# A change to a kernel

A Trainium2 kernel in raw Bass. Each change is traced through the code before it is run; then its result is given, and at the end why.

## The inputs

The reference program's inputs, by name, type and shape:

~~~text
x: float32 [6250, 256]
src: int32 [200000]
dst: int32 [200000]
L0_gnn_W: float32 [256, 256]
L0_gnn_b: float32 [256]
L0_mix_Wqkv: float32 [768, 256]
L0_mix_ln1_g: float32 [256]
L0_mix_ln1_b: float32 [256]
L0_mix_W1: float32 [256, 256]
L0_mix_b1: float32 [256]
L0_mix_W2: float32 [256, 256]
L0_mix_b2: float32 [256]
L0_mix_ln2_g: float32 [256]
L0_mix_ln2_b: float32 [256]
L0_ffn_gate_w: float32 [256, 8]
L0_ffn_gate_b: float32 [8]
L0_ffn_w1: float32 [8, 256, 1024]
L0_ffn_b1: float32 [8, 1024]
L0_ffn_w2: float32 [8, 1024, 256]
L0_ffn_b2: float32 [8, 256]
~~~

## The kernel

This version passes the check below. Parts that the changes do not touch are left out, as marked.

~~~python
from contextlib import ExitStack
import concourse.bass as bass
from concourse import mybir
ACT = mybir.ActivationFunctionType
ALU = mybir.AluOpType
AX = mybir.AxisListType
F32 = mybir.dt.float32
F32R = mybir.dt.float32r
F16 = mybir.dt.float16
I32 = mybir.dt.int32
U32 = mybir.dt.uint32
I16 = mybir.dt.int16
P = 128
D = 256
NEXP = 8
HID = 1024
ROW = 64
RING = 16
EB = 8
# ... lines 20 to 25 stand in the diff
    chunks = -(-int(per_tile + 4 * per_tile ** 0.5) // P)
# ... lines 27 to 30 left out
class Streams:
# ... lines 32 to 45 left out
    def wait(self, eng, *tokens):
        seen = self.waited.setdefault(eng, {})
        for token in tokens:
            if token is None or seen.get(token[0], 0) >= token[1]:
                continue
            seen[token[0]] = token[1]
            self.at[eng] = max(self.at[eng], self.end.get(token, 0.0) + LAT)
            self.prog[eng].append(lambda x, s=self.sems[token[0]], v=token[1]: x.wait_ge(s, v))
    def do(self, eng, fn, *tokens, us=None):
        self.wait(eng, *tokens)
        self.prog[eng].append(fn)
        self.at[eng] += us or USUAL[eng]
    def op(self, eng, fn, *tokens, us=None):
        self.wait(eng, *tokens)
        self.count[eng] = self.count.get(eng, 0) + 1
        self.prog[eng].append(lambda x, s=self.sems[eng]: fn(x).then_inc(s, 1))
        self.at[eng] += us or USUAL[eng]
        self.end[eng, self.count[eng]] = self.at[eng]
        return eng, self.count[eng]
    def dma(self, eng, name, fn, *tokens, us=0.5):
        self.wait(eng, *tokens)
        self.count[name] = self.count.get(name, 0) + 16
        self.prog[eng].append(lambda x, s=self.sems[name]: fn(x).then_inc(s, 16))
        self.at[eng] += 1.04 if eng == "pool" else USUAL[eng]
        self.at["queues"] = max(self.at["queues"], self.at[eng]) + us
        self.end[name, self.count[name]] = self.at["queues"] + 1.8
        return name, self.count[name]
    def last(self, name):
        return (name, self.count[name]) if self.count.get(name) else None
# ... lines 75 to 82 left out
        self.done = set()
    def add(self, key, make, cond=lambda: True):
        self.items.append((key, cond, make))
# ... lines 86 to 107 left out
def interleave(S, threads, until=lambda: False):
    while not until():
        ready = [(t - th.bonus, n) for n, th in enumerate(threads) for t in (th.start(S),) if t is not None]
# ... lines 111 to 114 left out
class Rounds(Streams):
# ... lines 116 to 119 left out
    def cut(self):
        for e, c in self.cuts.items():
            c.append(len(self.prog[e]))
    def wait(self, eng, *tokens):
        seen = self.waited.setdefault((eng, None), {})
        here = self.waited.setdefault((eng, self.tag), {})
        for token in tokens:
            if token is None or max(seen.get(token[0], 0), here.get(token[0], 0)) >= token[1]:
                continue
            here[token[0]] = token[1]
            self.prog[eng].append((self.tag, lambda x, s=self.sems[token[0]], v=token[1]: x.wait_ge(s, v), None, 0))
    def do(self, eng, fn, *tokens):
        self.wait(eng, *tokens)
        self.prog[eng].append((self.tag, fn, None, 0))
# ... lines 134 to 139 left out
    def op(self, eng, fn, *tokens):
        return self.signalling(eng, eng, 1, fn, tokens)
    def dma(self, eng, name, fn, *tokens):
        return self.signalling(eng, name, 16, fn, tokens)
    def play(self, eng, x, nc, counts, needs):
# ... lines 145 to 147 left out
        counts = counts(x) if counts else None
# ... lines 149 to 164 left out
        parts = []
# ... lines 166 to 171 left out
        for part, tags in parts:
            tags = sorted(tags)
            assert len({t[0] for t in tags}) < 2 and len(tags) < 3
            if not tags:
# ... lines 176 to 192 stand in the diff
def build(nc, dims, xp, eds, srcf, dstf, blast, gnn_w, gnn_b, wqkvt, ln1_g, ln1_b, w1t, b1, w2t, b2,
          ln2_g, ln2_b, gate_w, gate_b, fw1, fb1, fw2, fb2, out):
    N, E, NT, NP, RW, CAP = (dims[k] for k in ("N", "E", "NT", "NP", "RW", "CAP"))
    NCH, ND = dims["NCH"], dims["ND"]
    NBE = -(-NCH // EB)
    NPAIR = -(-NT // 2)
    NROW = P * RW
    EC = RW * ROW
    NSLOT = -(-CAP // P)
# ... lines 202 to 207 stand in the diff
    KEYS = NSLOT * NEXP
    tab = nc.dram_tensor("tab", [NP, 2 * D], F16).ap()
    d16 = nc.dram_tensor("d16", [NROW, ROW], I16).ap()
    near = nc.dram_tensor("near", [NROW, 2, 2, ROW], F16).ap()
    xr = nc.dram_tensor("xr", [NP, 2 * D], F32).ap()
    acc = nc.dram_tensor("acc", [NP, D], F32).ap()
    qd = nc.dram_tensor("qd", [NPAIR, P, 2, D], F32).ap()
    turns = sorted([((k + 1) / ND, 0) for k in range(ND)] + [((k + 1) / (NPAIR - ND), 1) for k in range(NPAIR - ND)])
    GD = [g for g, (_, kind) in enumerate(turns) if kind == 0]
    GG = [g for g, (_, kind) in enumerate(turns) if kind == 1]
# ... lines 218 to 220 left out
    GROUPS = list(zip(cuts, cuts[1:] + [NPAIR]))
    MB = 3
    GW = 2 * max(b - a for a, b in GROUPS)
# ... lines 224 to 230 left out
    DT = [t for g in GD for t in pair(g)]
    GT = [t for g in GG for t in pair(g)]
    outer = ExitStack()
    with outer:
        def sbo(name, shape, dt):
            return outer.enter_context(nc.sbuf_tensor(name, shape, dt))
        ident = sbo("ident", [P, P], F32)
# ... lines 238 to 241 left out
        logits = sbo("logits", [P, NT, NEXP], F32)
        base = sbo("base", [P, NEXP], F32)
# ... lines 244 to 262 stand in the diff
            ctxr = ExitStack()
# ... lines 264 to 287 left out
            wgt = {n: [sb(f"{n}{s}", [P, 2, D], F32R) for s in "hl"] for n in ("w1", "w2")}
# ... lines 289 to 300 left out
            kve = [sb(f"kve{s}", [P, 2, 132], F32R) for s in "hl"]
# ... lines 302 to 320 left out
            def wk(alloc, name, n, dt=F32):
                return [alloc(f"{name}{i}", [P, 2, D], dt) for i in range(n)]
# ... lines 323 to 342 left out
            worst = sa("worst", [1, 2], F32)
# ... lines 344 to 353 stand in the diff
            pick = sa("pick", [64, P], F32)
# ... lines 355 to 358 left out
            def dve_rsqrt(S, v, y, t, tok):
# ... lines 360 to 362 left out
                for _ in range(3):
                    tok = S.op("dve", lambda x: x.tensor_tensor(t, y, y, ALU.mult), tok, us=0.1)
                    tok = S.op("dve", lambda x: x.scalar_tensor_tensor(t, t, -0.5, v, ALU.mult, ALU.mult), tok, us=0.1)
                    tok = S.op("dve", lambda x: x.scalar_tensor_tensor(y, t, 1.5, y, ALU.add, ALU.mult), tok, us=0.1)
                return tok
            def split_late(S, hi, lo, src, key, *tok):
                yield "act", *tok
                a = S.op("act", lambda x: x.activation(hi, src, ACT.Copy), *tok, us=0.5)
                yield "dve", a
                free[key] = S.op("dve", lambda x: x.tensor_tensor(lo, src, hi.bitcast(F32), ALU.subtract), a, *tok, us=0.6)
# ... lines 373 to 375 left out
            def matmuls(S, jobs, *tok, us=None):
                for n, (o, l, r, s, e) in enumerate(jobs):
                    fn = lambda x, o=o, l=l, r=r, s=s, e=e: x.matmul(o, l, r, start=s, stop=e)
                    if n + 1 < len(jobs):
                        S.do("pe", fn, *tok, us=us)
                    else:
                        return S.op("pe", fn, *tok, us=us)
            def three(o, lhs, rhs):
                todo = [(l[a], r[b]) for l, r in zip(lhs, rhs) for a, b in ((0, 0), (0, 1), (1, 0))]
                return [(o, l, r, i == 0, i + 1 == len(todo)) for i, (l, r) in enumerate(todo)]
            def transposes(S, jobs, eye, *tok):
                for n, (o, i) in enumerate(jobs):
                    fn = lambda x, o=o, i=i: x.transpose(o, i, eye[:, :])
                    if n + 1 < len(jobs):
                        S.do("pe", fn, *tok)
                    else:
                        return S.op("pe", fn, *tok)
# ... lines 393 to 456 left out
            t_dst = S.dma("sp", "dst", lambda x: x.dma_start(dstw, bass.AP(dstf.tensor, 0, [[EC, P], [1, EC + 1]])), us=3.0)
            for g in range(3, min(5, NPAIR)):
                load_x(g)
            t_src = S.dma("sp", "src", lambda x: x.dma_start(srcs, bass.AP(srcf.tensor, 0, [[EC, P], [1, EC + ROW]])), us=3.0)
# ... lines 461 to 672 left out
                c = free["qp"] = S.op("dve", lambda x: x.scalar_tensor_tensor(
                    qe, qe, 1.0, qp[:, :, 0:n], ALU.min, ALU.add), c, us=0.6)
# ... lines 675 to 684 left out
                t_kf[g] = free["kp"] = S.op("dve", lambda x: x.scalar_tensor_tensor(
                    ke, ke, 1.0, kp[:, 0:nj, :], ALU.min, ALU.add), d, us=0.6)
# ... lines 687 to 748 left out
            def counts():
                for t in range(NT):
                    yield "dve", emitted(t_row, t)
                    count(t)
# ... lines 753 to 827 left out
            for e in ("act", "sp", "pe", "pool", "dve"):
                S.wait(e, free["kv"], *[S.last(n) for n in ("dve", "act", "pool", "pe", "near", "d16", "q0", "q1", "tab")])
# ... lines 830 to 835 left out
            def weight(name, shape, dt):
                nonlocal offset
                size = 4 * shape[1] * shape[2] if shape else 0
                place[name] = offset, offset + size
                offset += size
                return sw(name, shape, dt)
# ... lines 842 to 846 left out
            halfw = lambda k, s, i: weight(f"w{k + 1}{'hl'[s]}{i}", [P, 2, HID] if k == 0 else [P, HID // P, D], F32R)
# ... lines 848 to 857 stand in the diff
            ews[0][0] = [halfw(0, s, 0) for s in range(2)]
# ... lines 859 to 864 left out
            codes = sb("codes", [P, 2, GW], F32)
# ... lines 866 to 868 left out
            msk = sb("msk", [P, 2, 2, ROW], F16)
# ... lines 870 to 887 stand in the diff
                return lambda x: x.scalar_tensor_tensor(out, in0, scalar, in1, op0, op1, accum_out=lnb["bsm"][which][:, j:j + 1])
            def layernorm(S, src, dst, junk, n, which, tok, *late):
                sm, mn, sq, ve, rs, nm = (lnb[k][which] for k in ("bsm", "bmn", "bsq", "bve", "brs", "bnm"))
# ... lines 891 to 935 left out
                    d = free["BT"] = S.op("dve", lambda x, j=j: x.tensor_tensor(
                        xh[:, j, :].rearrange("p (h m n) -> p h m n", h=2, m=4),
                        tv[:, :, 0:P].rearrange("p h (m n) -> p h m n", m=4),
                        rden[:, j, :, :].unsqueeze(3).to_broadcast([P, 2, 4, 32]), ALU.mult), c, free.get(("xh", g % 2)), us=0.34)
# ... lines 940 to 946 left out
                did["xl", g] = t_xl = S.op("dve", lambda x: x.tensor_tensor(
                    xl[:, 0:nj, :], xb[:, 0:nj, :], bc["ln2_b"][:, :].unsqueeze(1).to_broadcast([P, nj, D]), ALU.add), t_x, t_bc, free.get(("xl", g % 2)), us=0.6)
# ... lines 949 to 1000 left out
            def closing(S, g, did, agg, key, t_agg):
# ... lines 1002 to 1032 left out
                for j in range(nj):
                    jobs += [(BW[:, j * 8:(j + 1) * 8], vb[:, c2, j * P:(j + 1) * P], gw[:, c2, :], c2 == 0, c2 == 1) for c2 in range(2)]
# ... lines 1035 to 1041 stand in the diff
                w = hi - lo
                lg = logits[:, lo:hi, :]
                ht, of, h16 = hot[:, 0:w, :], offs[:, 0:w, :], hot16[:, 0:w, :]
                c = {n: v[:, 0:w] for n, v in col.items()}
                slot, part, code = posi[:, 0, 0:w], posi[:, 1:3, 0:w], codes[:, :, 0:w]
# ... lines 1047 to 1059 left out
                yield "dve", a
# ... lines 1061 to 1066 stand in the diff
                yield "act", t_s
# ... lines 1068 to 1111 left out
                a = free["route"] = t_ev[k2] = dv(lambda x: x.tensor_tensor(fl(meta[:, :, :]), fl(meta[:, :, :]), bk2[:, 0:2 * KEYS], ALU.add), last, us=0.2)
                if hi == NT:
# ... lines 1114 to 1127 stand in the diff
                    raw.append(load_expert(S, k, 0, over(n)))
                for k in range(2):
                    for h in range(4):
                        src, hi, lo = (v[:, :, :].rearrange("p a b -> p (a b)")[:, h * 2 * D:(h + 1) * 2 * D] for v in (ewr[k], *ews[0][k]))
                        yield "act", raw[k], *wants(f"w{k + 1}h0")
                        a = S.op("act", lambda x, hi=hi, src=src: x.activation(hi, src, ACT.Copy), raw[k], over(f"w{k + 1}h0"), us=0.5)
                        yield "dve", a, *wants(f"w{k + 1}l0")
# ... lines 1135 to 1143 stand in the diff
                      for i in range(2)]
                for g in range(NPAIR):
                    buf = tb[(g // 2) % 2][:, g % 2]
                    for j, t in enumerate(pair(g)):
                        a = S.op("dve", lambda x, buf=buf, j=j, t=t: x.tensor_scalar(
                            buf[:, j, 0:D], hw[:, t, :], dup[:, t:t + 1], None, ALU.mult), tok, used.get(g - 4))
                        a = S.op("dve", lambda x, buf=buf, j=j, t=t: x.scalar_tensor_tensor(
# ... lines 1151 to 1156 stand in the diff
                did = {}
                batches = [(i, min(i + NB, 64)) for i in range(0, 64, NB)]
                nbatch = len(batches)
# ... lines 1160 to 1280 left out
                def chunks(g):
# ... lines 1282 to 1290 left out
                    for j, t in enumerate(ts):
                        m = GT.index(t)
                        for k in range(NCH):
# ... lines 1294 to 1296 left out
                            for h in range(2):
# ... lines 1298 to 1301 left out
                                if h == 1:
                                    t_put[i] = S.op("pe", fn)
# ... lines 1304 to 1310 stand in the diff
                ends = sorted(range(NPAIR), key=lambda g: (min(g, NPAIR - 2), g in GD))
# ... lines 1312 to 1333 left out
                def over(name):
                    lo, hi = place[name]
                    toks = [t_dense.get(k, False) for k in range(max(ND - 2, 0), ND)
                            if lo < (XB, XB // 2)[k % 2] and hi > (XB // 2, 0)[k % 2]]
                    if hi > XB and lo < XB + TB:
                        toks += [t_rows.get((ND - 1, min(NT - 1, (XB + TB - lo - 1) // (4 * D))), False)] if ND else []
# ... lines 1340 to 1347 stand in the diff
                z = xrb[0]
# ... lines 1349 to 1351 left out
                t_src = S.dma("sp", "src", lambda x: x.dma_start(srcs, bass.AP(srcf.tensor, 0, [[EC, P], [1, EC + ROW]])))
                t_dst = S.dma("sp", "dst", lambda x: x.dma_start(dstw, bass.AP(dstf.tensor, 0, [[EC, P], [1, EC + 1]])))
                S.wait("dve", t_src, t_dst)
                S.op("dve", lambda x: x.tensor_scalar(lo7, dsts, 127, None, ALU.bitwise_and))
                a = S.op("dve", lambda x: x.tensor_scalar(hi7, dsts, 7, None, ALU.arith_shift_right))
                S.wait("dve", a)
# ... lines 1358 to 1362 left out
                def deg_dve(x):
                    with x.Fori(0, EC) as i:
                        x.wait_ge(hand["go"], 1)
                        x.sem_clear(hand["go"])
                        x.tensor_copy(dcol[:, 0:1], lo7[:, bass.ds(i, 1)])
                        x.tensor_copy(hcol[:, 0:1], hi7[:, bass.ds(i, 1)]).then_inc(hand["col"], 1)
                        x.wait_ge(hand["col"], 1)
                        x.sem_clear(hand["col"])
                        x.tensor_scalar(o1, iota16[:, :], dcol[:, 0:1], None, ALU.is_equal)
                        x.tensor_scalar(o2, iota16[:, :], hcol[:, 0:1], None, ALU.is_equal).then_inc(hand["eq"], 1)
                def deg_pe(x):
                    x.sem_inc(hand["go"], 1)
                    with x.Fori(0, EC):
                        x.wait_ge(hand["eq"], 1)
                        x.sem_clear(hand["eq"])
# ... lines 1378 to 1404 left out
                    x.sem_clear(hand["row"])
# ... lines 1406 to 1413 left out
                        x.tensor_copy(wide, dc.to_broadcast([P, P])).then_inc(hand["col"], 1)
# ... lines 1415 to 1420 left out
                        x.sem_inc(hand["idxp"], 1)
                        x.sem_inc(hand["eq"], 1)
# ... lines 1423 to 1425 left out
                        x.tensor_tensor(new, new, bank[7][:, D:2 * D], ALU.add).then_inc(hand["put"], 1)
# ... lines 1427 to 1433 left out
                def agg_pool(x):
                    x.sem_inc(hand["go"], 1)
                    with x.Fori(0, EC) as i:
# ... lines 1437 to 1444 left out
                        x.sem_inc(hand["go"], 1)
# ... lines 1446 to 1449 left out
                S.wait("dve", t_acc)
                S.wait("pe", t_acc)
                did = {}
                used = {}
                for g in range(NPAIR):
# ... lines 1455 to 1460 left out
                    drain(attend(S, g, did))
                    drain(mixer(S, g, did))
                    drain(closing(S, g, did, rings[:, g % 2].rearrange("p j c -> p (j c)"), "ag", a))
                    used[g] = free["ag"]
                    for lo, hi in GROUPS:
                        if g + 1 == hi:
                            drain(route(S, pair(lo)[0], pair(hi - 1)[-1] + 1, lambda: None, lambda: (0, MM0), {}))
                drain(first_expert(S, lambda name: used[NPAIR - 1]))
# ... lines 1469 to 1472 left out
            free.update(start)
# ... lines 1474 to 1481 stand in the diff
                S.play(e, x)
                which = x.value_load(flag[0:1, 0:1], min_val=0, max_val=1)
                with nc.If(which != 0):
# ... lines 1485 to 1501 stand in the diff
            return ctx.enter_context(nc.sbuf_tensor(name, shape, dt))
        names = (["sp", "pool", "act", "dve", "pe", "w1", "w2"]
                 + [f"rb{i}" for i in range(RB)] + [f"ob{i}" for i in range(2 * OB)])
# ... lines 1505 to 1525 stand in the diff
            e, u = UNITS[i]
            for j, b in enumerate(of(u)):
                k = slot(i) + j
                t_rb[i, j] = S.dma("pool", f"rb{k}", lambda x, k=k, key=e * NSLOT + b: x.indirect_dma_start(
# ... lines 1530 to 1539 stand in the diff
                S.do("pe", lambda x, o=o, s=s: x.transpose(o, s, ident[:, :]))
            a = S.op("pe", lambda x: x.transpose(jobs[-1][0], jobs[-1][1], ident[:, :]))
            tv = tp[:, :].rearrange("p (c n) -> p c n", c=2)[:, :, 0:n * P]
            xh, xl = (v[i % (NEAR + 1)][:, :, 0:n * P] for v in xs)
            a = S.op("act", lambda x: x.activation(xh, tv, ACT.Copy), a, free.get(("xs", i % (NEAR + 1))))
            t_xs[i] = free["tp", i % 2] = S.op("dve", lambda x: x.tensor_tensor(xl, tv, xh.bitcast(F32), ALU.subtract), a, free.get(("xs", i % (NEAR + 1))))
            S.tag = None
        def products(todo, *tok):
            S.wait("pe", *tok)
            for o, l, r, first, last in todo[:-1]:
                S.do("pe", lambda x, o=o, l=l, r=r, first=first, last=last: x.matmul(o, l, r, start=first, stop=last))
            o, l, r, first, last = todo[-1]
            return S.op("pe", lambda x: x.matmul(o, l, r, start=first, stop=last))
# ... lines 1553 to 1559 stand in the diff
                          (c, a, b) == (0, 0, 0), (c, a, b) == (1, 1, 0)) for c in range(2) for a, b in ((0, 0), (0, 1), (1, 0))]
# ... lines 1561 to 1569 left out
            t_h[i, q] = free["hf", q % HB] = S.op("dve", lambda x: x.tensor_tensor(hl, f, hh.bitcast(F32), ALU.subtract), a)
            S.tag = None
        def output(i, q):
            e, u = UNITS[i]
            n = len(of(u))
# ... lines 1575 to 1581 stand in the diff
                a = products(todo, t_h[i, q], t_ws.get((e, 1)), free.get(("y", i % 2)) if q == 0 else None)
# ... lines 1583 to 1605 stand in the diff
                bounds_check=N - 1, oob_is_err=False), t_out[i]) for j, b in enumerate(bl)]
        def weights(e):
            for k in range(2):
# ... lines 1609 to 1615 stand in the diff
                        ewr[k][:, :, :], (fw1, fw2)[k][e + 1].rearrange("(c p) f -> p c f", p=P)), t_ws[e, k])
        def steps(gen, n):
            for _ in range(n):
# ... lines 1619 to 1656 stand in the diff
                    lead(e, x)
# ... lines 1658 to 1668 left out
    dims = shapes(n, e)
# ... lines 1670 to 1687 left out
        fw2=c(g["L0_ffn_w2"]), fb2=c(g["L0_ffn_b2"]))
# ... lines 1689 to 1692 left out
    dims, arrays = layout(inputs)
# ... lines 1694 to 1696 left out
    build(nc, dims, out=out, **args)
    r = run_bass_kernel_spmd(nc, [arrays], core_ids=[0])
    return r.results[0]["out"]
~~~

## The check

Each version is built for the chip and then run in the instruction-level simulator with its race detector on. The run must end, and the outputs must be finite and agree with the reference within bounds. A version can fail by a data race, a semaphore race, a deadlock, NaN or inf, wrong values, a read of memory that it has not written, or a refusal by the build. The simulator fills memory that was never written with NaN and refuses most reads of bytes that still belong to an earlier tile. The race detector takes semaphore waits and drains, with what follows from them, as order. Queue order serves between TensorE's matmuls and transposes, except in the row-tile case below; on another engine it does not order a compute instruction's write after an earlier compute instruction's read, whatever the distance. It also counts as data races, when nothing orders them, two engines on one PSUM bank and 32-partition quadrant, reads included; two matmuls from different row tiles of one tiling mode into one bank and quadrant; and two Pool instructions in which different Q7 cores both read or both write the same 16 partitions, the cores being counted from each operand's start partition. A wait on an engine's compute instruction covers its earlier compute instructions. Most reads of SBUF or PSUM bytes last written under another tensor's name are refused, padding included.

## Change 1, to the kernel above

~~~diff
--- before.py
+++ after.py
@@ -20,6 +20,8 @@
 DENSE = 64
 TSCALE = 2048.0
 PAD_SLOTS = 1 << 20
+NEARLY = 2
+NHF = 4
 def shapes(n, e):
     nt = -(-n // P)
     per_tile = e * P / n
@@ -176,17 +178,17 @@
                 emit(part, ())
                 continue
             n, least = needs(tags[-1])
-            with nc.If(counts[n] >= least):
+            with nc.If(counts(n) >= least):
                 emit(part, ())
             with nc.Else():
                 emit(part if len(tags) == 1 else (), tags)
             if len(tags) == 2:
                 assert needs(tags[0]) == (n, least - 1)
-                with nc.If(counts[n] == least - 1):
+                with nc.If(counts(n) == least - 1):
                     emit(part, tags[1:])
                 with nc.Else():
                     pass
-                with nc.If(counts[n] < least - 1):
+                with nc.If(counts(n) < least - 1):
                     emit(part, tags)
                 with nc.Else():
                     pass
@@ -202,6 +204,7 @@
     VLAST = N - (NT - 1) * P
     NRE = NT + NT % 2
     KB = min(5, 256 // NT)
+    HC = HID // P
     NB = 2 * KB
     XR = 9
     assert 0 < VLAST < P and NSLOT <= 8
@@ -244,19 +247,24 @@
         meta = sbo("meta", [P, 2, KEYS], F32)
         mprob, mtok = meta[:, 0, :], meta[:, 1, :]
         token = sbo("token", [P, KEYS], U32)
-        blocks = sbo("blocks", [1, NEXP], I32)
+        state = sbo("state", [1, 3, 2, NEXP // 2 + 1], I32)
+        blocks, weigh = state[:, 0], state[:, 1].bitcast(F32)
+        words, wordf = state[:, 2, :, 0], state[:, 2, :, 1].bitcast(F32)
+        etok = sbo("etok", [P, 2 * NEARLY], U32)
+        xs = [[sbo(f"xs{s}{i}", [P, 2, D], F32R) for i in range(NEARLY)] for s in "hl"]
+        hf = sbo("hf", [P, NHF, 2, D], F32)
         cnt = sbo("cnt", [1, NEXP], F32)
         bank = [outer.enter_context(nc.psum_tensor(f"bank{i}", [P, 512], F32)) for i in range(8)]
         names = ["sp", "pool", "act", "dve", "pe"]
         dmas = (["blast", "dst", "dst1", "src", "srcg", "w", "bc", "d16", "near", "out", "accz"]
                 + [f"x{i}" for i in range(XR)] + [f"row{i}" for i in range(8)]
-                + [f"ring{i}" for i in range(RING)] + [f"ed{i}" for i in range(2)] + ["tab", "ew1", "ew2", "eb"]
+                + [f"ring{i}" for i in range(RING)] + [f"ed{i}" for i in range(2)] + ["tab", "ew1", "ew2", "eb", "eb1"] + [f"sx{i}" for i in range(2 * NEARLY)]
                 + [f"tw{i}" for i in range(3)] + [f"nb{i}" for i in range(3)]
                 + [f"xb{i}" for i in range(2)]
                 + [f"q{i}" for i in range(2)] + [f"xr{i}" for i in range(2)] + [f"ag{i}" for i in range(2)])
         sems = {n: outer.enter_context(nc.semaphore(f"s_{n}")) for n in names + dmas}
         hand = {n: outer.enter_context(nc.semaphore(f"g_{n}"))
-                for n in ("go", "col", "row", "idxp", "eq", "sum", "new", "tab", "acc", "put", "done", "join")}
+                for n in ("go", "col", "row", "idxp", "eq", "sum", "new", "tab", "acc", "put", "done", "join", "ready", "counted")}
         with ExitStack() as ctx:
             def sb(name, shape, dt):
                 return ctx.enter_context(nc.sbuf_tensor(name, shape, dt))
@@ -344,10 +352,10 @@
             st = sa("st", [P, 4, 6], F32)
             vex = sa("vex", [P, NT], F32)
             xbuf = sa("xbuf", [P, XR, 2, D], F32)
-            xT = [wk(sa, f"xT{s}", 2, F32R) for s in "hl"]
+            xT = xs
             gT = [v[0] for v in xT]
-            qp, kp = (wk(sa, n, 1)[0] for n in ("qp", "kp"))
-            kf = wk(sa, "kf", 2)
+            qp, kp = hf[:, 0], hf[:, 1]
+            kf = [hf[:, 2 + i] for i in range(2)]
             qf = wk(sa, "qf", 2)
             gst = wk(sa, "gst", 1)[0]
             lbs = gst[0:64]
@@ -848,10 +856,10 @@
             XB, TB = 4 * NT * D, 2 * scr
             ews[1][0] = [halfw(0, s, 1) for s in range(2)]
             b2s = weight("b2s", [P, NEXP, D], F32)
-            b1s = weight("b1s", [P, NEXP, HID // P], F32)
             pad(XB // 2)
             ewr = [weight("w1raw", [P, 2, HID], F32), weight("w2raw", [P, HID // P, D], F32)]
             ews[0][1][0] = halfw(1, 0, 0)
+            b1s = weight("b1s", [P, NEXP, HID // P], F32)
             pad(XB)
             ews[1][1] = [halfw(1, s, 1) for s in range(2)]
             ews[0][1][1] = halfw(1, 1, 0)
@@ -870,18 +878,20 @@
             mrg = sb("mrg", [P, 2, 2, ROW], F16)
             lst = sb("lst", [P, 2, 2, 2, ROW], F16)
             sel2 = sb("sel2", [P, 2, 2, ROW, 2], F16)
-            ohs = sb("ohs", [P, 2, NB, P], F16)
-            ohr = sb("ohr", [P, 2, NB, 2 * NT], F16)
-            ring = sb("ring", [P, RING, 2 * D], F16)
             ohe = sb("ohe", [P, 2, EB, P], F16)
             edb = sb("edb", [P, 2, NCH, 2], I32)
             dl2 = sb("dl2", [P, 2, NCH, 2], F16)
-            split = [wk(sb, f"spl{s}", 2, F32R) for s in "hl"]
+            split = xs
             xlb, mix, xhb = wk(sb, "xlb", 2), wk(sb, "mix", 3), wk(sb, "xhb", 2)
-            qb, xbb, xnb, x1b, vb, gel = (wk(sb, n, 1)[0] for n in ("qb", "xbb", "xnb", "x1b", "vb", "gel"))
+            xnb, vb = (wk(sb, n, 1)[0] for n in ("xnb", "vb"))
+            qb, xbb, x1b, gel = (hf[:, i] for i in range(4))
             xrb = [sb(f"xrb{i}", [P, 2, 2 * D], F32) for i in range(2)]
             lnb = {n: [sb(f"{n}{i}", [P, 2, k] if k else [P, 2], F32) for i in range(3)]
                    for n, k in (("bsm", 0), ("bmn", 0), ("bsq", 0), ("bve", 0), ("brs", 0), ("bnm", 0))}
+            ring = sb("ring", [P, RING, 2 * D], F16)
+            ohb = sb("ohb", [P, max(4 * NB * (P // 2 + NT), 8 * D * NEARLY)], F16)
+            ohs = ohb[:, 0:2 * NB * P].rearrange("p (k b n) -> p k b n", k=2, b=NB)
+            ohr = ohb[:, 2 * NB * P:4 * NB * (P // 2 + NT)].rearrange("p (k b n) -> p k b n", k=2, b=NB)
             rings = ring[:, 0:8, :].rearrange("p a b -> p (a b)").bitcast(F32).rearrange("p (k j c) -> p k j c", k=4, j=2)
             MM0, MM1, AG0, AG1, AG2, BT, BH, BW = bank
             def summed(out, in0, scalar, in1, op0, op1, j, which):
@@ -1035,7 +1045,7 @@
                 yield "pe", b
                 b = free["vb"] = matmuls(S, jobs, b, t_bc, us=0.217)
                 yield "dve", b
-                free["BW"] = free["logits"] = S.op("dve", lambda x: x.tensor_tensor(
+                did["BW", g] = free["BW"] = free["logits"] = S.op("dve", lambda x: x.tensor_tensor(
                     logits[:, ts[0]:ts[-1] + 1, :], BW[:, 0:nj * 8].rearrange("p (j e) -> p j e", j=nj),
                     gbc[:, :].unsqueeze(1).to_broadcast([P, nj, NEXP]), ALU.add), b, us=0.1)
             def route(S, lo, hi, bank_free, next_bank, t_ev):
@@ -1061,6 +1071,11 @@
                 a = dv(lambda x: x.tensor_reduce(c["b"], ht, AX.X, ALU.max), a)
                 yield "dve", a
                 a = dv(lambda x: x.tensor_tensor(h16, ht, wide(c["b"]), ALU.is_equal), a)
+                if lo == 0:
+                    for k in range(NEXP // 2 + 1):
+                        t_w = dv(lambda x, k=k: x.memset(weigh[:, :, k], float(16 ** k)), us=0.08)
+                    yield "dve", t_w
+                    S.wait("dve", t_w)
                 if hi == NT:
                     yield "dve", a
                     a = dv(lambda x: x.tensor_scalar(hot16[:, w - 1, :], hot16[:, w - 1, :], valid[:, 0:1], None, ALU.mult), a, us=0.08)
@@ -1114,14 +1129,25 @@
                     yield "dve", a
                     dv(lambda x: x.tensor_copy(token[:, :], mtok), a)
                     a = dv(lambda x: x.tensor_tensor(cnt[:, :], base[0:1, :], limit[0:1, :], ALU.subtract), a, us=0.08)
+                    S.do("dve", lambda x: x.sem_inc(hand["ready"], 1), a)
                     yield "dve", a
-                    a = dv(lambda x: x.tensor_scalar(blocks[:, :], cnt[:, :], float(CAP + P - 1), None, ALU.add), a, us=0.08)
+                    bl = blocks[:, :, 0:NEXP // 2]
+                    a = dv(lambda x: x.tensor_scalar(bl, cnt[:, :].rearrange("p (a b) -> p a b", a=2), float(CAP + P - 1), None, ALU.add), a, us=0.08)
                     yield "dve", a
-                    dv(lambda x: x.tensor_scalar(blocks[:, :], blocks[:, :], 7, None, ALU.arith_shift_right), a, us=0.08)
+                    a = dv(lambda x: x.tensor_scalar(bl, bl, 7, None, ALU.arith_shift_right), a, us=0.08)
+                    yield "dve", a
+                    a = dv(lambda x: x.scalar_tensor_tensor(weigh, blocks, float(NSLOT), weigh, ALU.min, ALU.mult), a, free.get("again"), us=0.08)
+                    yield "dve", a
+                    a = dv(lambda x: x.tensor_reduce(wordf, weigh, AX.X, ALU.add), a, us=0.08)
+                    yield "dve", a
+                    a = dv(lambda x: x.tensor_copy(words, wordf), a, us=0.08)
+                    S.do("dve", lambda x: x.sem_inc(hand["counted"], 1), a)
             def load_expert(S, k, e, *tok):
                 return S.dma("sp", f"ew{k + 1}", lambda x: x.dma_start(ewr[k][:, :, :], (fw1, fw2)[k][e].rearrange("(c p) f -> p c f", p=P)), *tok, us=4.5)
             def first_expert(S, over):
                 wants = lambda *names: [lambda n=n: over(n) for n in names]
+                yield "sp", *wants("b1s")
+                free["b1s"] = S.dma("sp", "eb1", lambda x: x.dma_start(b1s[:, :, :], fb1.rearrange("e (c p) -> p e c", p=P), allow_slow_non_contiguous=True), over("b1s"), us=0.1)
                 raw = []
                 for k, n in enumerate(("w1raw", "w2raw")):
                     yield "sp", *wants(n)
@@ -1135,9 +1161,9 @@
                         b = S.op("dve", lambda x, hi=hi, lo=lo, src=src: x.tensor_tensor(lo, src, hi.bitcast(F32), ALU.subtract), a,
                                  over(f"w{k + 1}l0"), us=0.6)
                     load_expert(S, k, 1, b)
-                yield "sp", *wants("b1s", "b2s")
+                    free["split", k] = b
+                yield "sp", *wants("b2s")
                 S.dma("sp", "eb", lambda x: x.dma_start(b2s[:, :, :], fb2.rearrange("(a e) d -> a e d", a=1).partition_broadcast(P)), over("b2s"))
-                S.dma("sp", "eb", lambda x: x.dma_start(b1s[:, :, :], fb1.rearrange("e (c p) -> p e c", p=P), allow_slow_non_contiguous=True), over("b1s"))
             def table_again(S, tok):
                 used = {}
                 tb = [xrb[i][:, :, :].rearrange("p a b -> p (a b)").bitcast(F16).rearrange("p (k j c) -> p k j c", k=2, j=2)
@@ -1151,6 +1177,8 @@
                             buf[:, j, D:2 * D], hw[:, t, :], dup[:, t:t + 1], buf[:, j, 0:D], ALU.mult, ALU.subtract), a)
                     used[g] = S.dma("sp", f"tw{g % 3}", lambda x, buf=buf, g=g: x.dma_start(rows(tab, g), buf[:, 0:len(pair(g)), :]), a, used.get(g - 3))
                 return [used[g] for g in range(NPAIR - 3, NPAIR)]
+            def again(S):
+                free["again"] = S.op("pool", lambda x: x.iota(blocks[:, :, NEXP // 2], [[0, 2]], base=1, channel_multiplier=0))
             def fast(S):
                 t_adj, t_nb, t_sel, t_used, t_dense = {}, {}, {}, {}, {}
                 t_mm, t_ev, t_oh, t_rows = {}, {}, {}, {}
@@ -1304,7 +1332,74 @@
                                 else:
                                     S.do("pe", fn, t_ring[m, k], t_ohe[m, k // EB])
                     t_sum[g] = t_put[number[GT.index(ts[-1]), NCH - 1]]
-                th = {n: Thread(b) for n, b in (("close", 0.01), ("second", 0.03), ("first", 0.01), ("sum", 0.01), ("fetch", 0.32),
+                def choose():
+                    n = min(2 * NEARLY, NSLOT)
+                    v = codes[:, 0, 0:n]
+                    yield "dve", free["route"]
+                    a = S.op("dve", lambda x: x.scalar_tensor_tensor(v, mtok[:, 0:n], float(NP - 1), mtok[:, 0:n], ALU.is_lt, ALU.mult), free["route"], us=0.1)
+                    for i in range(NEARLY):
+                        c = S.op("dve", lambda x, i=i: x.tensor_scalar(
+                            blocks[:, i, NEXP // 2:], base[0:1, 0:1], float(min(2 * P * (i + 1), CAP)), None, ALU.is_lt), us=0.08)
+                    yield "dve", a
+                    a = S.op("dve", lambda x: x.tensor_copy(etok[:, 0:n], v), a, us=0.08)
+                    yield "pool", a
+                    sx = ohb[:, 0:8 * D * NEARLY].bitcast(F32).rearrange("p (k c) -> p k c", k=2 * NEARLY)
+                    for b in range(n):
+                        yield "pool", a, lambda: t_mm.get((len(DT) - 1, nbatch - 1), False) if DT else None
+                        free["sx", b] = S.dma("pool", f"sx{b}", lambda x, b=b: x.indirect_dma_start(
+                            sx[:, b, :], None, xr[0:2 * P * GROUPS[-2][1], :], bass.IndirectOffsetOnAxis(ap=etok[:, b:b + 1], axis=0)), a, c,
+                            *t_mm.values(), *[S.last(f"xr{i}") for i in range(2)])
+                units = [[b for b in (2 * i, 2 * i + 1) if b < NSLOT] for i in range(NEARLY) if 2 * i < NSLOT]
+                t_in = {}
+                def turned():
+                    sx = ohb[:, 0:8 * D * NEARLY].bitcast(F32).rearrange("p (k c) -> p k c", k=2 * NEARLY)
+                    tb, done = AG2, {"tb": free.get(("AG", 2))}
+                    for i, bl in enumerate(units):
+                        n = len(bl) * P
+                        yield "pe", *[emitted(free, ("sx", b)) for b in bl], done.get("tb")
+                        a = transposes(S, [(tb[:, c * D + j * P:c * D + (j + 1) * P], sx[:, b, c * P:(c + 1) * P])
+                                           for j, b in enumerate(bl) for c in range(2)], ident, *[free["sx", b] for b in bl], done.get("tb"))
+                        xh, xl = (v[i][:, :, 0:n] for v in xs)
+                        yield from split_late(S, xh, xl, tb[:, :].rearrange("p (c n) -> p c n", c=2)[:, :, 0:n], "early", a)
+                        t_in[i] = done["tb"] = free["early"]
+                    yield "act", None
+                    S.op("act", lambda x: x.activation(lnb["bve"][0][:, :], lnb["bve"][0][:, :], ACT.Exp), S.last("dve"), us=1.5)
+                def early():
+                    hs = [wgt["w1"], wgt["w2"]]
+                    first, second = ews[0]
+                    hb = (BT, (AG0, AG1)[ND % 2])
+                    t_h, t_r, t_o = {}, {-2: free.get("BT"), -1: free.get(("AG", ND % 2))}, {}
+                    quarters = [(i, q) for i in range(len(units)) for q in range(HC // 2)]
+                    for k in range(len(quarters) + 2):
+                        if k < len(quarters):
+                            i, q = quarters[k]
+                            n = len(units[i]) * P
+                            jobs = []
+                            for h in (2 * q, 2 * q + 1):
+                                jobs += three(hb[k % 2][:, (h % 2) * D:(h % 2) * D + n], [[w[:, c, h * P:(h + 1) * P] for w in first] for c in range(2)],
+                                              [[v[i][:, c, 0:n] for v in xs] for c in range(2)])
+                            yield "pe", emitted(t_in, i), emitted(free, ("split", 0)), t_r.get(k - 2)
+                            t_h[k] = matmuls(S, jobs, t_in[i], free["split", 0], t_r.get(k - 2))
+                        if 0 <= k - 2:
+                            i, q = quarters[k - 2]
+                            yb, nb = (BH, BW)[i], len(units[i])
+                            jobs = [(yb[:, j * D:(j + 1) * D], hs[k % 2][a][:, h - 2 * q, j * P:(j + 1) * P], second[c][:, h, :],
+                                     (j, h, a, c) == (0, 0, 0, 0), (j, h, a, c) == (nb - 1, HC - 1, 1, 0))
+                                    for j in range(nb) for h in (2 * q, 2 * q + 1) for a, c in ((0, 0), (0, 1), (1, 0))]
+                            ready = lambda i=i: did.get(("BW", ends[-1]), False) if i else free.get("BH")
+                            yield "pe", free["early", k - 2], emitted(free, ("split", 1)), ready
+                            t_o[k - 2] = matmuls(S, jobs, free["early", k - 2], free["split", 1], ready())
+                        if 0 <= k - 1 < len(quarters):
+                            i, q = quarters[k - 1]
+                            n = len(units[i]) * P
+                            f = hf[:, (k - 1) % NHF, :, 0:n]
+                            for h in (2 * q, 2 * q + 1):
+                                yield "act", t_h[k - 1], emitted(free, "b1s")
+                                c = t_r[k - 1] = S.op("act", lambda x, f=f, h=h, n=n, k=k: x.activation(
+                                    f[:, h % 2, :], hb[(k - 1) % 2][:, (h % 2) * D:(h % 2) * D + n], ACT.Relu, bias=b1s[:, 0, h:h + 1]),
+                                    t_h[k - 1], free["b1s"], free.get(("early", k - 1 - NHF)), free["x1b"], *free["xb"], free["qu"], us=0.36)
+                            yield from split_late(S, *[v[:, :, 0:n] for v in hs[(k - 1) % 2]], f, ("early", k - 1), c, t_o.get(k - 3, free["hs"]))
+                th = {n: Thread(b) for n, b in (("turned", 0.5), ("spec", -0.3), ("close", 0.01), ("second", 0.03), ("first", 0.01), ("sum", 0.01), ("fetch", 0.32),
                                                 ("edge", -0.37), ("gather", -0.48), ("prep", 1.36), ("build", 0.04), ("mark", 0.7),
                                                 ("hot", -0.02), ("load", -0.87), ("route", 0.35), ("dense", -0.04))}
                 when = lambda *c: (lambda: all(k < 0 or k in th[n].done for n, k in c))
@@ -1340,8 +1435,17 @@
                         toks += [free.get("owned", False)] if GG else []
                     return False if False in toks else max(toks, default=None)
                 th["load"].add(0, lambda: first_expert(S, over))
+                if len(GROUPS) > 1:
+                    th["spec"].add("choose", choose, when(("route", GROUPS[-2][0])))
+                    ready = lambda: (len(t_put) == len(parts) and all(len(th[n].done) == NPAIR for n in ("first", "second"))
+                                     and all(("AG", g) in did for g in (*GG[-1:], *GD[-2:-1])))
+                    th["turned"].add(0, turned, ready)
+                    th["spec"].add("early", early, ready)
+                else:
+                    again(S)
                 interleave(S, list(th.values()))
             def general(S):
+                again(S)
                 lo7, hi7 = dstn, srch[:, 0:EC]
                 oh = ohs[:, 0, :, :]
                 rowt = ohs[:, 1, 0:4, :].rearrange("p a b -> p (a b)")
@@ -1474,8 +1578,10 @@
             G = S.branch()
             general(G)
             for s in (F, G):
+                s.wait("sp", *[s.last(f"xr{i}") for i in range(2)])
+                s.do("sp", lambda x: x.sem_inc(hand["ready"], 1))
                 s.wait("sp", *[s.last(f"xr{i}") for i in range(2)], *[s.last(f"tw{i}") for i in range(3)], s.last("accz"),
-                       s.last("tab"), s.last("ew1"), s.last("ew2"), s.last("eb"))
+                       s.last("tab"), s.last("ew1"), s.last("ew2"), s.last("eb"), s.last("eb1"))
                 for e in s.prog:
                     s.do(e, lambda x: x.sem_inc(hand["join"], 1), s.last(e))
             def lead(e, x):
@@ -1485,17 +1591,17 @@
                     G.play(e, x)
                 with nc.Else():
                     F.play(e, x)
-        experts(nc, dims, lead, hand["join"], bank, ident, token, mprob, blocks, xr, ewr, ews, b1s, b2s, fw1, fw2, out)
-def experts(nc, dims, lead, join, bank, ident, token, mprob, blocks, xr, ewr, ews, b1s, b2s, fw1, fw2, out):
+        experts(nc, dims, lead, hand["join"], hand["ready"], hand["counted"], bank, ident, token, mprob, words, xr, xs, hf, ewr, ews, b1s, b2s, fw1, fw2, out)
+def experts(nc, dims, lead, join, ready, counted, bank, ident, token, mprob, words, xr, xs, hf, ewr, ews, b1s, b2s, fw1, fw2, out):
     N, NT, CAP = dims["N"], dims["NT"], dims["CAP"]
     NSLOT = -(-CAP // P)
     KEYS = NSLOT * NEXP
     HC = HID // P
     RB, OB = 16, 3
-    HB = 4
+    HB = NHF
     AHEAD, NEAR = 5, 2
     NU = -(-NSLOT // 2)
-    UNITS = [(e, u if e + 1 < NEXP else NU - 1 - u) for e in range(NEXP) for u in range(NU)]
+    UNITS = [(e, u) for e in range(NEXP) for u in range(NU)]
     of = lambda u: [b for b in (2 * u, 2 * u + 1) if b < NSLOT]
     with ExitStack() as ctx:
         def sb(name, shape, dt):
@@ -1505,21 +1611,17 @@
         sems = {n: ctx.enter_context(nc.semaphore(f"e_{n}")) for n in names}
         S = Rounds(sems)
         rbuf = sb("rbuf", [P, RB, 2 * D], F32)
-        xs = [[sb(f"xs{s}{i}", [P, 2, D], F32R) for i in range(NEAR + 1)] for s in "hl"]
-        hf = sb("hf", [P, HB, 2, D], F32)
         hs = [[sb(f"hs{s}{i}", [P, HC, D], F32R) for i in range(2)] for s in "hl"]
-        y1 = sb("y1", [P, 2, D], F32)
-        sm = sb("sm", [P, 2, D], F32)
+        xs = [[*v, *[sb(f"xs{s}{i}", [P, 2, D], F32R) for i in range(NEARLY, NEAR + 1)]] for s, v in zip("hl", xs)]
+        y1 = sb("y1", [P, 2, 2, D], F32)
         fin = sb("fin", [P, 2, D], I32)
         ng = sb("ng", [P, 2, D], F32)
         obuf = sb("obuf", [P, OB, 2, D], F32)
         dv = lambda fn, *tok: S.op("dve", fn, *(tok or (S.last("dve"),)))
         for e in S.prog:
-            S.do(e, lambda x: x.wait_ge(join, 5))
-        t_fill = S.op("dve", lambda x: x.memset(obuf[:, :, :, :].rearrange("p a b c -> p (a b c)"), 0.0))
-        S.wait("dve", t_fill)
+            S.do(e, (lambda x: x.wait_ge(ready, 2)) if e == "pool" else (lambda x: x.wait_ge(join, 5)))
+        tag = lambda i, j=0: (i, 0) if i < NEARLY else (i, j) if UNITS[i][1] or j else None
         toks = lambda key: token[:, key:key + 1]
-        S.cut()
         t_rb, t_xs, t_ws, t_raw, t_out, t_ob, t_h, t_y, t_used, free = ({} for _ in range(10))
         slot = lambda i: (2 * i) % RB
         def fetch(i):
@@ -1530,10 +1632,9 @@
                     rbuf[:, k, :], None, xr, bass.IndirectOffsetOnAxis(ap=toks(key), axis=0)),
                     t_out.get(i - RB // 2))
         def tokens(i):
-            u = UNITS[i][1]
-            n = len(of(u))
+            n = len(of(UNITS[i][1]))
             tp = bank[i % 2]
-            S.tag = (i, 0) if u else None
+            S.tag = None if i == NEARLY else tag(i)
             jobs = [(tp[:, c * D + j * P:c * D + (j + 1) * P], rbuf[:, slot(i) + j, c * P:(c + 1) * P]) for j in range(n) for c in range(2)]
             S.wait("pe", free.get(("tp", i % 2)), *[t_rb[i, j] for j in range(n)])
             for o, s in jobs[:-1]:
@@ -1553,7 +1654,7 @@
         def hidden(i, q):
             e, u = UNITS[i]
             n = len(of(u)) * P
-            S.tag = (i, 0) if u else None
+            S.tag = tag(i)
             todo = []
             for h in (2 * q, 2 * q + 1):
                 todo += [(bank[2 + q][:, (h % 2) * D:(h % 2) * D + n], ews[e % 2][0][a][:, c, h * P:(h + 1) * P], xs[b][i % (NEAR + 1)][:, c, 0:n],
@@ -1575,7 +1676,7 @@
             yb = bank[6 + i % 2]
             ends = q == HC // 2 - 1
             for j in reversed(range(n)) if ends else range(n):
-                S.tag = (i, j) if u or j else None
+                S.tag = tag(i, j)
                 todo = [(yb[:, j * D:(j + 1) * D], hs[a][i % 2][:, h, j * P:(j + 1) * P], ews[e % 2][1][c][:, h, :],
                          (j, h, a, c) == (0, 0, 0, 0), (j, h, a, c) == (0, HC - 1, 1, 0))
                         for h in (2 * q, 2 * q + 1) for a, c in ((0, 0), (0, 1), (1, 0))]
@@ -1583,23 +1684,30 @@
             if ends:
                 t_used[i] = t_y[i] = a
             S.tag = None
+        def biased(i):
+            e, u = UNITS[i]
+            n = len(of(u))
+            yb = bank[6 + i % 2][:, 0:n * D].rearrange("p (j d) -> p j d", j=n)
+            S.tag = tag(i) if i >= NEARLY else None
+            free["y", i % 2] = dv(lambda x: x.tensor_tensor(y1[:, i % 2, 0:n, :], yb, b2s[:, e, :].unsqueeze(1).to_broadcast([P, n, D]), ALU.add),
+                                  t_y[i], t_out.get(i - 2))
+            S.tag = None
         def results(i):
             e, u = UNITS[i]
             bl = of(u)
             n = len(bl)
-            yb = bank[6 + i % 2][:, 0:n * D].rearrange("p (j d) -> p j d", j=n)
-            yv, sv, fv, gv, o, x2 = y1[:, 0:n, :], sm[:, 0:n, :], fin[:, 0:n, :], ng[:, 0:n, :], obuf[:, i % OB, 0:n, :], rbuf[:, slot(i):slot(i) + n, D:2 * D]
-            S.tag = (i, 0) if u else None
-            dv(lambda x: x.tensor_tensor(yv, yb, b2s[:, e, :].unsqueeze(1).to_broadcast([P, n, D]), ALU.add), t_y[i], S.last("dve"))
-            a = free["y", i % 2] = S.last("dve")
+            y = y1[:, i % 2, 0:n, :]
+            f, g, o, x2 = fin[:, 0:n, :], ng[:, 0:n, :], obuf[:, i % OB, 0:n, :], rbuf[:, slot(i):slot(i) + n, D:2 * D]
+            S.tag = tag(i) if i >= NEARLY else None
+            c = free["y", i % 2]
+            a = dv(lambda x: x.tensor_scalar(g, y, 0.0, None, ALU.is_lt), c, t_out.get(i - 1))
+            dv(lambda x: x.tensor_scalar(f, y, 0.0, 0.0, ALU.mult, ALU.is_equal), c)
+            a = dv(lambda x: x.scalar_tensor_tensor(g, y, 0.0, g, ALU.is_gt, ALU.subtract), a)
             for j, b in enumerate(bl):
-                c = dv(lambda x, j=j, b=b: x.tensor_scalar(y1[:, j, :], y1[:, j, :], mprob[:, e * NSLOT + b:e * NSLOT + b + 1], None, ALU.mult), a)
-            a = dv(lambda x: x.tensor_scalar(gv, yv, 0.0, None, ALU.is_lt), c)
-            dv(lambda x: x.tensor_scalar(fv, yv, 0.0, 0.0, ALU.mult, ALU.is_equal), c)
-            a = dv(lambda x: x.scalar_tensor_tensor(gv, yv, 0.0, gv, ALU.is_gt, ALU.subtract), a)
-            b = dv(lambda x: x.tensor_tensor(sv, yv, x2, ALU.add), c)
-            a = dv(lambda x: x.scalar_tensor_tensor(o, gv, 1.0e4, x2, ALU.mult, ALU.add), a, *t_ob.get(i - OB, ()))
-            t_out[i] = dv(lambda x: x.copy_predicated(o, fv, sv), a, b)
+                c = dv(lambda x, j=j, b=b: x.scalar_tensor_tensor(
+                    y[:, j, :], y[:, j, :], mprob[:, e * NSLOT + b:e * NSLOT + b + 1], x2[:, j, :], ALU.mult, ALU.add), a, *[t_rb[i, k] for k in range(n) if i < NEARLY])
+            a = dv(lambda x: x.scalar_tensor_tensor(o, g, 1.0e4, x2, ALU.mult, ALU.add), a, *t_ob.get(i - OB, ()))
+            t_out[i] = dv(lambda x: x.copy_predicated(o, f, y), a, c)
             S.tag = None
             t_ob[i] = [S.dma("pool", f"ob{2 * (i % OB) + j}", lambda x, j=j, b=b: x.indirect_dma_start(
                 out, bass.IndirectOffsetOnAxis(ap=toks(e * NSLOT + b), axis=0), obuf[:, i % OB, j, :], None,
@@ -1609,7 +1717,7 @@
                 for s in range(0, 2 * HID, D * 2):
                     src, hi, lo = (v[:, :, :].rearrange("p a b -> p (a b)")[:, s:s + 2 * D] for v in (ewr[k], *ews[e % 2][k]))
                     a = S.op("act", lambda x, hi=hi, src=src: x.activation(hi, src, ACT.Copy), t_raw.get((e, k)), t_used.get((e - 1) * NU - 1))
-                    t_ws[e, k] = S.op("dve", lambda x, hi=hi, lo=lo, src=src: x.tensor_tensor(lo, src, hi.bitcast(F32), ALU.subtract), a)
+                    t_ws[e, k] = S.op(("dve", "pool")[k], lambda x, hi=hi, lo=lo, src=src: x.tensor_tensor(lo, src, hi.bitcast(F32), ALU.subtract), a)
                     yield
                 if e + 1 < NEXP:
                     t_raw[e + 1, k] = S.dma("sp", f"w{k + 1}", lambda x, k=k: x.dma_start(
@@ -1619,38 +1727,49 @@
                 next(gen, None)
         nothing = lambda: iter(())
         Q = HC // 2
-        for i in range(min(AHEAD, len(UNITS))):
+        for i in sorted(range(min(AHEAD, len(UNITS))), key=lambda i: (i != NEARLY, i)):
             fetch(i)
-        for i in range(min(NEAR, len(UNITS))):
+        S.wait("dve", S.op("act", lambda x: x.activation(obuf[:, :, :, :].rearrange("p a b c -> p (a b c)"), ident[:, 0:1].to_broadcast([P, OB * 2 * D]), ACT.Copy, scale=0.0)))
+        tokens(NEARLY)
+        for i in range(NEARLY):
             S.cut()
             tokens(i)
         split = nothing()
-        for i in range(len(UNITS)):
+        for i in range(len(UNITS) + 1):
+            now, last = i < len(UNITS), i > 0
+            S.cut()
+            if now:
+                hidden(i, 0)
+                hidden(i, 1)
             S.cut()
             if i + AHEAD < len(UNITS):
                 fetch(i + AHEAD)
-            if i + NEAR < len(UNITS):
+            if NEARLY < i + NEAR < len(UNITS):
                 tokens(i + NEAR)
-            if i % NU == 0 and i + NU < len(UNITS):
+            S.cut()
+            if last:
+                output(i - 1, 2)
+                output(i - 1, 3)
+                biased(i - 1)
+                results(i - 1)
+            if now and UNITS[i][1] == 0 and UNITS[i][0] + 1 < NEXP:
                 split = weights(UNITS[i][0] + 1)
             S.cut()
-            for q in range(Q):
-                hidden(i, q)
-                steps(split, 2)
-            for q in range(Q):
-                output(i, q)
-            S.cut()
-            if i:
-                results(i - 1)
-                if i % NU == NU - 1:
+            if now:
+                for q in range(2):
+                    hidden(i, 2 + q)
+                    steps(split, (2, 2)[i] if i < NEARLY else 2)
+                    output(i, q)
+                if UNITS[i][1] == NU - 1:
                     steps(split, 2 * HC)
-        S.cut()
-        results(len(UNITS) - 1)
         S.cut()
         S.wait("sp", *[S.last(f"ob{i}") for i in range(2 * OB)])
         def counts(x):
-            return [x.value_load(blocks[0:1, e:e + 1], min_val=0, max_val=NT + 1) for e in range(NEXP)]
-        needs = lambda tag: (UNITS[tag[0]][0], 2 * UNITS[tag[0]][1] + tag[1] + 1)
+            x.wait_ge(counted, 1)
+            w = [x.value_load(words[0:1, k:k + 1], min_val=0, max_val=(1 << 17) - 1) for k in range(2)]
+            return lambda n: (w[n // (NEXP // 2 + 1)] >> (4 * (n % (NEXP // 2 + 1)))) & 15
+        place = lambda e: e + e // (NEXP // 2)
+        needs = lambda tag: (place(UNITS[tag[0]][0]), 2 * UNITS[tag[0]][1] + tag[1] + 1) if tag[0] >= NEARLY else (NEXP // 2 + tag[0] * (NEXP // 2 + 1), 1)
         with nc.Block() as block:
             def engine(e):
                 def body(x):
~~~

### Trace

**Step 1. Hunks in order.**
- Constants NEARLY=2 and NHF=4; `counts[n]` becomes `counts(n)`; HC in `build`.
- `state` [1,3,2,5] I32 replaces `blocks`, with views `blocks`, `weigh`, `words`, `wordf`. `etok` is added, and `xs` and `hf` move to the outer scope. New semaphores: `eb1`, `sx0..3`, `ready`, `counted`.
- `xT`, `split`, `qp`, `kp`, `kf`, `qb`, `xbb`, `x1b`, `gel` become views of `xs`/`hf`; `b1s` moves; `ohs`/`ohr` become views of `ohb`.
- `route` packs block counts into two words. `first_expert` loads `b1s` first. `again` sets two flags.
- `fast` gains `choose`, `turned`, `early`, on banks AG2, BT, AG0/AG1, BH, BW.
- The sp tail increments `ready`. In `experts` Pool waits on `ready`, UNITS order changes, `biased` splits off `results`, Pool does half of the weight split, and the loop is skewed.

**Step 2. Packed counts.** Does a word overflow or lose precision? `min` with NSLOT bounds four counts at 8, and a flag is 0 or 1. The maximum is 8·(1+16+256+4096)+65536 = 100488, below 2^17 and exact in fp32. `place(3)`=3 and `place(4)`=5, so expert 4 reads word 1, shift 0. Early unit 0 needs index 4 (word 0, shift 16), and unit 1 index 9 (word 1, shift 16). `blocks[:, i, 4:]` is that column. Indices agree.

**Step 3. Who writes the flag column and `weigh`?** `weigh` is memset for k=0..4 when `lo == 0`, and dve waits `t_w`. The flags are written in `again` (Pool iota, base 1, two elements), or in `choose` on dve. The last route multiplies after `a` and `free.get("again")`; a wait on a later dve count covers an earlier `choose`. `choose` is gated on the route of GROUPS[-2], but nothing printed forces its emission before the last route. The last route still needs the last group's closing passes, so lateness is possible only if the scheduler lags. This stays a small risk.

**Step 4. `words`.** `wordf` is written by reduce, copied to `words` after `a`, and `sem_inc(counted)` waits on that copy. Each engine that calls `counts` does `x.wait_ge(counted, 1)` before `value_load`. In both branches only the call with hi == NT increments. Closed.

**Step 5. `ohb`.** ohs takes 2·NB·P and ohr 4·NB·NT elements, together 4·NB·(P/2+NT). sx takes 8·256·2 = 4096 F16 = 2048 F32 = 4 rows of 512, one `xr` row each. The DMA into sx waits on `*t_mm.values()`, with the last dense batch required first, and those matmuls are the readers of ohs/ohr. The name is the same tensor. Closed.

**Step 6. Gather of `xr`.** The source is cut to `xr[0:2*P*GROUPS[-2][1], :]`, so later stores to higher rows do not touch it. Pads are turned into 0 by `is_lt NP-1` times the token. The stores are waited on through `S.last("xr0"/"xr1")`. The xr store lines are left out.

**Step 7. Early matmuls.** Quarters 0..7, k=0..9. k=0 uses BT after `free["BT"]`; k=1 uses AG(ND%2) after its key; k=2 waits `t_r[0]`. Hidden quarter k-1 goes to `hs[(k-1)%2]`, after `t_o.get(k-3)`, the previous reader of that pair. At k=3 quarter 2 reuses pair 0 after `t_o[0]`; the last output, k=9, reads pair 1 of quarter 7. `hf` slots wrap at 4 and wait on `("early", k-5)`.
Accumulation: the start flag falls only on (j,h,a,c)=(0,0,0,0). The Trainium skill, PSUM page, states that `first_mm` clears the whole bank in the written quadrants, so j=1 in other columns then overwrites. Correct.
BW waits for `did["BW", ends[-1]]`. BH takes only `free.get("BH")`, and `ready` asks for `first` and `second` but not `close`. Whether closing uses BH or BT is left out. The separate treatment of BW suggests closing uses only BW here, but no printed line proves it.

**Step 8. `xs` in `turned`.** Could the act write of hi overtake old readers of `split`? It waits for PE token `a`, later on PE than all emitted `first` and `second` matmuls. That covers matmul readers; non-PE readers, if any, stand in left-out lines. The Exp over `bve[0]` is guarded by `S.last("dve")`.

**Step 9. `ready` in `experts`.** dve increments after the token copy and `cnt`; sp increments after the xr stores. `wait_ge(ready, 2)` needs both, so it is unambiguous. Pool then gathers into `rbuf` while others may still be before `join`. `rbuf` is allocated after `ctx` is released, so its first 20 KiB (slots 0..9) could lie under old buffers. Readers still active are `wgt`, `sx` and perhaps the last closing accesses. `wgt` comes after 24 left-out lines of `ctx`, and `sx` was moved behind `ring`. No address can be formed, so the overlap stays unproved.

**Step 10. Pool weight split.** The operands are SBUF only, legal for Pool. It waits on act's `a`, and act waited for `join` and `t_used`; the lo write is thereby ordered after its old users. PE waits on `t_ws[e,1]`, now a Pool token, and act's hi follows transitively. Closed.

**Step 11. Tags and cuts.** `tokens(2)` is untagged, then cut, tokens(0), cut, tokens(1). In iteration 1 the parts are hidden(1,0..1) tag (1,0); fetch plus tokens(3); output(0,2..3) tag (0,0) with untagged results; hidden(1,2..3) with output(1,0..1). Each part holds tags of one unit. The last iteration, i=len(UNITS), has only the output part. At the start of expert e+1, output(i-1,3) has already set `t_used`. Closed.

**Step 12. `biased` and `results`.** y1 has two slots and waits `t_out[i-2]`. In results, f and the first g op read y; the multiply-add writes y after `a`, issued later than f, so the wait covers both. `fin` is rewritten after a wait on biased(i), which follows copy_predicated(i-1) on dve. For i<2, where tokens(i) may be skipped, `t_rb` is waited explicitly. `obuf` is zeroed by act with scale 0 of `ident`, and dve waits for it. Closed.

**Step 13. xs index 2.** tokens(2) writes the new third buffer, not the early results in indices 0 and 1. Its transposes use bank 0, not banks 6 and 7 that hold early output. Closed.

**Step 14. Semaphores and space.** Kernel, hand and expert semaphores total about 117, below the 256 on the core that the Trainium skill overview gives, of which some are reserved. Closed.

**Step 15. Weighing.** No printed line yields a certain fault. The riskiest new access is Pool's early write of `rbuf` before `join`; its data dependences close with `wait_ge(ready, 2)`, while its address overlap rests on left-out allocations. Second is BH/BT against closing. If either failed, it would be a data race. The forecast is a pass.

Verdict before the run: it passes the check (chance of passing: 69 in 100).

### Result

The version failed with a data race.

~~~text
RaceCondition: Single-core race (core 0)
WRITE(rbuf) without proper synchronization with prior op WRITE(w1h) which is Activation instruction #1254, but this WRITE is only synchronized with Activation instructions through #1251. The current op is SDMA packets on SWDGE queue 0 (qPoolDynamic) engines 0,1,2,3,4,5,6,7,8,9,10,11,12,13,14,15 (#665 on engine 0).
Prior Instruction I-7783 : ACT Activation wait:S[s_act]>=1253 out=[dt.float32r@w1h_set:[[512, 128], [1, 512]]] in=[dt.float32@hf_set+1024:[[2048, 128], [1, 512]], 0, 1, 0] func=ActivationFunctionType.Copy  update:S[s_act]++1
Current Instruction I-4252 :  PL DMACopy out=[dt.float32@rbuf_set:[[8192, 128], [1, 512]]] in=[dt.float32@xr_set:[[512, 6272], [1, 512]], dt.uint32@token_set:[[64, 128], [1, 1]], R[Pool_last_index_4250]] queue=qPoolDynamic mode=Copy oob_is_err=True cce_op=AluOpType.bypass single_packet=False ant_dge_precooked=False  update:S[e_rb0]+=16
~~~

## Trying a fix

Step 9 left this overlap unproved. Pool's fetch into `rbuf` slot 0 (semaphore `e_rb0`) hits `w1h`, which ACT #1254 writes in `early`; `ready` orders only through #1251. `rbuf` needs a place above `wgt` (8 KiB, starting below 2 KiB); the join wait can stay off Pool.

~~~diff
--- before.py
+++ after.py
@@ -1611,11 +1611,11 @@
         sems = {n: ctx.enter_context(nc.semaphore(f"e_{n}")) for n in names}
         S = Rounds(sems)
+        y1 = sb("y1", [P, 2, 2, D], F32)
+        fin = sb("fin", [P, 2, D], I32)
+        obuf = sb("obuf", [P, OB, 2, D], F32)
         rbuf = sb("rbuf", [P, RB, 2 * D], F32)
         hs = [[sb(f"hs{s}{i}", [P, HC, D], F32R) for i in range(2)] for s in "hl"]
         xs = [[*v, *[sb(f"xs{s}{i}", [P, 2, D], F32R) for i in range(NEARLY, NEAR + 1)]] for s, v in zip("hl", xs)]
-        y1 = sb("y1", [P, 2, 2, D], F32)
-        fin = sb("fin", [P, 2, D], I32)
         ng = sb("ng", [P, 2, D], F32)
-        obuf = sb("obuf", [P, OB, 2, D], F32)
         dv = lambda fn, *tok: S.op("dve", fn, *(tok or (S.last("dve"),)))
         for e in S.prog:
~~~

`y1`, `fin` and `obuf` take 12 KiB and are first written after the join, so `rbuf` clears `wgt`. Slots 0 to 13, the ones fetched before a join-ordered wait, end at 40 KiB. The printed buffers ahead of `lnb` sum to about 44 KiB, and `ohb` lies higher still. The space total is unchanged. The risk is a left-out buffer, or an allocation order other than the printed one, that brings another live reader under the moved range. Chance of passing: 68 in 100.

The patched version passed the check.

The run confirms that this layout leaves no reported race and right values in the simulator; it was not run on a chip. The patch cures the fault by layout: no Pool wait is added, and the early fetches and all of the change stay. The margin rests on left-out allocations and on fourteen early slots, so a larger `AHEAD` or `early` scratch could bring an overlap back. Making Pool wait for `early` before its fetches would also mend it.

## Why change 1 failed

The rule: an engine released by a narrower wait may write only bytes whose last users are covered by that wait or by other order that holds before the write, such as another wait or a drain. It comes from the release of one scope's buffers to the next. Before the change `wait_ge(join, 5)` on Pool covered every engine's last instruction, wherever `rbuf` was placed; `early` came with the change, and the same wait would have covered it.

A chip could be harmed too. The Trainium skill's architecture overview calls unsynchronised concurrent access to one memory a real hazard, so gathered rows, or the split hidden values that `early` keeps in `w1h`, could be overwritten (not run).

The trace in hindsight. Step 9 reached the place and left it open: it listed `wgt` as still active, then wrote "No address can be formed, so the overlap stays unproved". Step 15 ranked it first but forecast a pass, saying that "its data dependences close with `wait_ge(ready, 2)`". That wait orders the token and `xr` data; it does not order every engine that still uses the bytes of `rbuf`. Step 9 also undercounted the early writes: it named slots 0..9, but `fetch(5)` and `fetch(6)` add slots 10..13 before Pool has any order after `join`.

The printed code gave strong evidence. Only Pool lost `join`, `rbuf` heads the new scope, and `wgt` stands above the other inner buffers that are printed, where `early` newly writes it late in the branch. The exact address is not printed, but the missing order is, and no line closes it.

The doubt in step 7 about BH and BT is no fault shown by any run: that code stands unchanged in the patched version. The semaphore count of 117 and the packed maximum of 100488 recount correctly.

To carry over. When one engine's join is weakened so that it can write ahead into a buffer of a new scope, check that its new wait, with any other wait before the write, covers the last readers and writers of the released buffers that may lie below, as well as the producers of its data. An overlap that cannot be ruled out stays open.
